# A change to a kernel

A Trainium2 kernel in raw Bass. Each change is traced through the code before it is run; then its result is given, and at the end why.

## The inputs

The reference program's inputs, by name, type and shape:

~~~text
x: float32 [32, 112, 256]
ctx_1024: float32 [32, 375, 256]
mask_BxS2_bk1: bool [32, 375]
L0_attn_q_a: float32 [16, 256, 64]
L0_attn_q_b: float32 [16, 64, 16]
L0_attn_k_a: float32 [16, 256, 64]
L0_attn_k_b: float32 [16, 64, 16]
L0_attn_v_w: float32 [256, 256]
L0_attn_v_b: float32 [256]
L0_attn_o_w: float32 [256, 256]
L0_attn_o_b: float32 [256]
L0_xattn_Wq: float32 [256, 512]
L0_xattn_Wkv: float32 [256, 1024]
L0_xattn_Wo: float32 [512, 256]
L0_xattn_ln_x_g: float32 [256]
L0_xattn_ln_x_b: float32 [256]
L0_xattn_ln_l_g: float32 [256]
L0_xattn_ln_l_b: float32 [256]
L0_xattn_ln_o_g: float32 [256]
L0_xattn_ln_o_b: float32 [256]
L0_ffn_router_w: float32 [256, 8]
L0_ffn_router_b: float32 [8]
L0_ffn_W1: float32 [8, 256, 128]
L0_ffn_b1: float32 [8, 128]
L0_ffn_W2: float32 [8, 128, 256]
L0_ffn_b2: float32 [8, 256]
L1_attn_W_DQ: float32 [256, 64]
L1_attn_W_UQ: float32 [64, 256]
L1_attn_W_QR: float32 [64, 128]
L1_attn_W_DKV: float32 [256, 64]
L1_attn_W_UK: float32 [64, 256]
L1_attn_W_UV: float32 [64, 256]
L1_attn_W_KR: float32 [256, 8]
L1_attn_W_O: float32 [256, 256]
L1_xattn_Wq: float32 [256, 256]
L1_xattn_Wk: float32 [256, 256]
L1_xattn_Wv: float32 [256, 256]
L1_xattn_Wo: float32 [256, 256]
L1_xattn_bo: float32 [256]
L1_ffn_wq: float32 [256, 256]
L1_ffn_wk: float32 [256, 256]
L1_ffn_wv: float32 [256, 256]
L1_ffn_wp: float32 [256, 256]
L1_ffn_wo: float32 [256, 256]
L1_ffn_ln1_g: float32 [256]
L1_ffn_ln1_b: float32 [256]
L1_ffn_ln2_g: float32 [256]
L1_ffn_ln2_b: float32 [256]
L1_ffn_sel_w: float32 [256, 32]
L1_ffn_keys: float32 [32, 256, 128]
L1_ffn_values: float32 [32, 128, 256]
~~~

## The kernel

This version passes the check below. Parts that the changes do not touch are left out, as marked.

~~~python
from contextlib import ExitStack
import numpy as np
import concourse.bass as bass
from concourse import mybir
F32 = mybir.dt.float32
U8 = mybir.dt.uint8
ACT = mybir.ActivationFunctionType
ALU = mybir.AluOpType
AX_X = mybir.AxisListType.X
P = 128
T = 112
D = 256
DC = D // P
H = 16
HD = D // H
SLOT = 32
HS = P // SLOT
HG = H // HS
S2 = 375
CC = 3
CK = S2 // CC
KQ = S2 + T
XH, XD = 8, 64
# ... lines 24 to 44 left out
REGION = TOKENS
# ... lines 46 to 112 left out
def bc(ap, axis, n):
    v = ap.unsqueeze(axis)
    shape = list(v.shape)
    shape[axis] = n
    return v.to_broadcast(shape)
class Chain:
    def __init__(self, eng, sem, once=None):
        self.eng, self.sem, self.once = eng, sem, once
# ... lines 121 to 142 left out
def over(eng, n, body, chain=None):
# ... lines 144 to 160 left out
def at_least(eng, sem, n):
    if not isinstance(n, int) or n > 0:
        eng.wait_ge(sem, n)
# ... lines 164 to 185 left out
def decoder(nc, t):
    NB = t["x"].shape[0]
    whole = ExitStack()
    with whole:
        def allocators(stack, tag):
            def sb(name, shape, dt=F32):
                return stack.enter_context(nc.sbuf_tensor(f"{tag}_{name}", shape, dt))
            def psum(name, shape=(P, 512)):
                return stack.enter_context(nc.psum_tensor(f"{tag}_{name}", list(shape), F32))
            sems = []
            def release():
                if sems:
                    nc.clear_and_free_semaphores(sems)
                    nc.all_engine_barrier()
            stack.callback(release)
            def sem(name):
                sems.append(nc.alloc_semaphore(f"{tag}_{name}"))
                return sems[-1]
            return sb, psum, sem
        sb, _, _ = allocators(whole, "g")
        X = sb("residual", [P, NB, D])
        C = sb("constants", [P, CONST_W])
        half = sb("minus_half", [P, 4])
        def const(name, parts=P):
            at, width = CONST[name]
            return C[0:parts, at:at + width]
        G = dict(NB=NB, X=X, constants=C, const=const, half=half, alloc=allocators, t=t)
        with ExitStack() as layer1:
            sb, _, sem = allocators(layer1, "d1")
            G["empty"], G["emptied"] = sb("empty", [P, D + 2]), sem("emptied")
            G["slots"] = nc.dram_tensor("expert_slots", [E1 * REGION + P, D + 2], F32).ap()
            G["replies"] = nc.dram_tensor("expert_replies", [TOKENS * K1 + P * TILES, D], F32).ap()
            G["slots0"] = nc.dram_tensor("first_slots", [E0 * REGION + P, D + 2], F32).ap()
            G["replies0"] = nc.dram_tensor("first_replies", [TOKENS * K0 + P * TILES0, D], F32).ap()
            G["emptied0"] = sem("emptied0")
            W1, ahead = layer1_weights(nc, G, layer1)
            with ExitStack() as ffn:
                M = first_weights(nc, G, ffn, W1)
                G["tables"] = dict(zero=[], loaded=sem("tables_loaded"))
                with ExitStack() as layer0:
                    W = load_layer0(nc, G, layer0, [M["everything"], ahead])
                    G["first"] = FirstDispatch(nc, G, layer0, M, W, W1)
# ... lines 228 to 235 stand in the diff
            routed_experts(nc, G, layer1, W1)
def rows_in_slots(w):
    return w.rearrange("(g a d) n -> a d g n", g=HG, a=HS)
def load_layer0(nc, G, stack, background):
    t, NB = G["t"], G["NB"]
    sb, _, sem = G["alloc"](stack, "w0")
    W = dict(wq=sb("wq", [P, DC, D]), wk=sb("wk", [P, DC, D]), wv=sb("wv", [P, DC, D]),
             wo=sb("wo", [P, DC, D]), vb=sb("vb", [P, DC]), ob=sb("ob", [P, D]),
             xq=sb("xq", [P, DC, 512]), xkv=sb("xkv", [P, DC, 1024]), xo=sb("xo", [P, 4, D]),
             lnx=sb("lnx", [P, 2, DC]), lnl=sb("lnl", [P, 2, DC]), lno=sb("lno", [P, 2, D]),
             ctx=[sb(f"ctx{i}", [P, CC, D]) for i in range(2)], mask=[sb(f"mask{i}", [P, S2], U8) for i in range(2)],
             ctx_loaded=[sem(f"ctx_loaded{i}") for i in range(2)], mask_loaded=[sem(f"mask_loaded{i}") for i in range(2)])
# ... lines 248 to 251 left out
    cross += [(W["lno"][:, i, :], t[f"L0_xattn_ln_o_{gb}"].partition_broadcast(P)) for i, gb in enumerate("gb")]
# ... lines 253 to 260 left out
    with ExitStack() as own:
        sbt, psum, sem = G["alloc"](own, "p0")
# ... lines 263 to 335 left out
def frames(eng, NB, body, chain=None, ahead=AHEAD, behind=BEHIND, turns=2, unroll=None):
# ... lines 337 to 354 left out
def attention(nc, G, stack, cfg):
    NB, const = G["NB"], G["const"]
    plan = cfg.plan
    U = plan.units
    sb, psum, sem = G["alloc"](stack, cfg.tag)
# ... lines 360 to 503 left out
        self.ahead, self.behind, self.turns, self.unroll = ahead, behind, turns, unroll
# ... lines 505 to 509 left out
class Timetable(Flow):
    def __init__(self, banks, steps, bankless, NB, turns, behind, grouped, until):
        super().__init__(banks, steps, bankless, ahead=NB, behind=behind, turns=turns)
        self.grouped, self.until, self.NB = grouped, until, NB
        self.spots = {}
        for e in range(NB + behind):
            for name in self.order:
                if self.due(name, e - self.age[name]):
                    self.spots[name, e - self.age[name]] = len(self.spots)
        self.n = -(-len(self.spots) // banks) * banks
    def due(self, name, b):
        if name in self.grouped and b % 4 != 3:
            return False
        return 0 <= b < self.until.get(name, self.NB)
    def spot_of(self, name, b):
        return self.spots[name, b], 0
def stream(nc, G, stack, cfg):
    NB, plan = G["NB"], cfg.plan
    sb, psum, sem = G["alloc"](stack, cfg.tag)
# ... lines 529 to 573 left out
        self.stats, self.mv = sb(f"stats{tag}", [P, 6]), sb(f"mv{tag}", [P, 2])
        self.var, self.rstd = sb(f"var{tag}", [P, 1]), sb(f"rstd{tag}", [P, 1])
        self.var_ready, self.rstd_ready = sem(f"var_ready{tag}"), sem(f"rstd_ready{tag}")
class Phase:
    pairs = False
    bounds = True
    scale = 1.0
# ... lines 581 to 583 left out
        self.nc, self.G, self.W = nc, G, W
        self.X, self.const = G["X"], G["const"]
        self.NB = G["NB"]
# ... lines 587 to 596 left out
    def allocate_norm(self, sb, sem, tag=""):
# ... lines 598 to 645 left out
    def ready(self, eng, name, b, claimed=None):
# ... lines 647 to 649 left out
    def ready_all(self, eng, names, b, claimed=None):
# ... lines 651 to 663 left out
        for _, name in last.values():
# ... lines 665 to 698 left out
class FirstDispatch:
# ... lines 700 to 702 left out
    PE = ("gT0", "gT1", "route", "rank")
# ... lines 704 to 706 left out
    def __init__(self, nc, G, stack, M, W, W1):
        self.nc, self.G, self.M = nc, G, M
        sb, _, _ = G["alloc"](stack, "d0")
        Q, E, K, NB = self.Q, E0, K0, G["NB"]
# ... lines 711 to 716 left out
        self.score, self.more, self.equal, self.run, self.again, self.taken, self.restart = (quarter("rv", 8 + i) for i in range(7))
# ... lines 718 to 721 left out
        self.stats = flat["ro"][:, 288:312].rearrange("p (q s) -> p q s", q=Q)
# ... lines 723 to 757 left out
    def pool(self, pool, name, b):
        gp = self.nc.gpsimd
        if name == "gpow":
            pool.wait_ge(self.var_ready, b // 4 + 1)
            gp.tensor_tensor(self.rstd[0:T, :], self.var[0:T, :], self.G["half"][0:T, 0:self.Q], ALU.pow).then_inc(self.rstd_ready, 1)
# ... lines 763 to 791 left out
                    ins = nc.tensor.matmul(bank[0:T, i * E:(i + 1) * E], self.xT[f][:, i * T:(i + 1) * T], self.M["route"][:, f, :],
                                           start=(f == 0), stop=(f == DC - 1))
# ... lines 794 to 813 left out
    def dve(self, dve, name, b, c, chain):
        nc, ring, phase, Q, E, K = self.nc, self.phase.ring, self.phase, self.Q, E0, K0
        X, g = self.G["X"], b // Q
        score, more, equal, run, again, taken = self.score, self.more, self.equal, self.run, self.again, self.taken
# ... lines 818 to 820 left out
        if name == "gstats":
            nc.vector.bn_stats(self.stats[0:T, b % Q, :], X[0:T, b, :]).then_inc(self.measured, 1)
# ... lines 823 to 846 left out
        elif name == "choose1":
# ... lines 848 to 860 left out
            chain.link(nc.vector.scalar_tensor_tensor(line(again), line(run), float(K), line(equal), ALU.is_le, ALU.mult))
            chain.link(nc.vector.tensor_tensor(more[0:T, :, :], more[0:T, :, :], again[0:T, :, :], ALU.add))
# ... lines 863 to 873 left out
        elif name == "choose2":
            c, _ = phase.plan.spot_of("rank", b)
# ... lines 876 to 880 left out
        elif name == "choose3":
# ... lines 882 to 889 left out
        elif name == "tag":
            self.landed(dve, b)
            dve.wait_ge(self.matched, g + 1)
            to = self.room(b)
            nc.vector.tensor_scalar(to[:, :, D], self.part("reply0", T)[:, 0:K], float(b * T * K), None, ALU.add)
            nc.vector.tensor_reduce(to[:, :, D + 1], self.match[0:T, b % Q, :, :], AX_X, ALU.add).then_inc(self.tagged, 1)
class LatentAttention(Phase):
    tag = "x0"
    scale = XD ** -0.5 * XD ** -0.5
# ... lines 899 to 911 stand in the diff
                              NB=self.NB, turns=2, behind=10, grouped=FirstDispatch.GROUPED, until=FirstDispatch.UNTIL)
    def allocate(self, sb, sem):
        self.norm, self.norm2 = self.allocate_norm(sb, sem), self.allocate_norm(sb, sem, "2")
        self.out_norm = self.allocate_norm(sb, sem, "3")
        self.cstats, self.cmv = sb("cstats", [P, CC, 6]), sb("cmv", [P, CC, 2])
        self.cvar, self.crstd = sb("cvar", [P, CC]), sb("crstd", [P, CC])
        self.cvar_ready, self.crstd_ready = sem("cvar_ready"), sem("crstd_ready")
        self.ctx, self.ctx_loaded = self.W["ctx"], self.W["ctx_loaded"]
        self.mask, self.mask_loaded = self.W["mask"], self.W["mask_loaded"]
        self.keep = sb("keep", [P, XK])
        self.xn, self.ctx_n = self.dispatch.spare, sb("ctx_n", [P, CC, D])
# ... lines 923 to 935 left out
        self.mask_used, self.set_up = sem("mask_used"), sem("set_up")
# ... lines 937 to 946 left out
    def pool_start(self, pool, chain):
        pool.memset(self.minus_one[:, :], -1.0).then_inc(self.power_ready, 1)
        pool.wait_ge(self.power_ready, 1)
        pool.memset(self.keep[:, S2:XK - 1], BIG).then_inc(self.set_up, 1)
        pool.memset(self.keep[:, XK - 1:XK], -BIG).then_inc(self.set_up, 1)
        pool.memset(self.kv[:, :, XK - 1:XK], 0.0).then_inc(self.set_up, 1)
# ... lines 953 to 1105 left out
    def act_start(self, act):
        self.arrived(act)
        act.wait_ge(self.set_up, 3)
        act.dma_start(self.G["slots"][E1 * REGION:E1 * REGION + P, :], self.G["empty"][:, :]).then_inc(self.G["emptied"], 16)
    def dve_start(self, dve, chain):
        self.arrived(dve)
        dve.wait_ge(self.set_up, 3)
    def dve(self, dve, name, b, par, c, body, chain):
        nc, ring, X = self.nc, self.ring, self.X
        ctx = self.ctx[par]
        if name in FirstDispatch.DVE:
            self.dispatch.dve(dve, name, b, c, chain)
        elif name == "stats":
            self.norm_stats(self.norm, X[0:T, b, :], chain)
            dve.wait_ge(self.ctx_loaded[par], loads(b, par))
# ... lines 1121 to 1171 left out
        elif name == "finish":
            project, at = self.plan.spot_of("project", b)
# ... lines 1174 to 1183 left out
def load_context(W, G, sp, batches, before_reuse=None):
    def load(b, par, before=None):
        if before is not None:
            before_reuse(before)
        sp.dma_start(W["ctx"][par][0:CK, :, :],
                     G["t"]["ctx_1024"][b].rearrange("(c p) d -> p c d", p=CK)).then_inc(W["ctx_loaded"][par], 16)
        sp.dma_start(W["mask"][par][0:T, :], G["t"]["mask"][b].partition_broadcast(T)).then_inc(W["mask_loaded"][par], 16)
# ... lines 1191 to 1280 left out
class CausalAttention(Streamed):
    tag = "a0"
    scale = HD ** -0.5
    def __init__(self, nc, G, W):
        super().__init__(nc, G, W)
        self.plan = Flow(4, [("stats", 0), ("scores", 2), ("f0", 3), ("k", 1), ("bound", 2), ("f1", 3), ("f2", 3), ("scale", 0),
                             ("top", 2), ("f3", 3), ("bias", 0), ("less", 2), ("onT", 4), ("q", 1), ("heads", 3), ("xT", 0),
                             ("v", 1), ("exp", 2), ("back", 3), ("project", 4)],
                         bankless=("stats", "scale", "bias", "scores", "bound", "top", "less", "exp"))
    def allocate(self, sb, sem):
# ... lines 1291 to 1300 left out
        self.xn_ready, self.set_up, self.x_biased = sem("xn_ready"), sem("set_up"), sem("x_biased")
        self.scored, self.bounded, self.topped = sem("scored"), sem("bounded"), sem("topped")
        self.lessened, self.exped = sem("lessened"), sem("exped")
    def sync(self, sp):
# ... lines 1305 to 1311 left out
        slots, empty = self.G["slots0"], self.G["empty"]
# ... lines 1313 to 1315 left out
        sp.dma_start(slots[E0 * REGION:E0 * REGION + P, :], empty[:, :]).then_inc(self.G["emptied0"], 16)
# ... lines 1317 to 1356 left out
    def act(self, act, name, b, par, c, body):
# ... lines 1358 to 1360 left out
        elif name == "q":
            bank = ring.take(act, c, body)
            for p in range(2):
                ins = nc.scalar.activation(self.q[par][:, p, :, :].rearrange("p f t -> p (f t)"), bank[:, 0:DC * T], ACT.Copy,
                                           scale=self.const("parity")[:, p:p + 1])
# ... lines 1366 to 1368 left out
        elif name == "v":
            if isinstance(b, int) and b == 0:
                act.wait_ge(self.set_up, 2)
            self.copy_out(act, c, body, self.v[par][0:T, :, 0:HD],
                          lambda bank: bank[0:T, 0:D].rearrange("t (h d) -> t h d", h=H))
        elif name == "exp":
            act.wait_ge(self.lessened, b + 1)
            self.reuse(act, "f3", b)
            nc.scalar.activation(self.probs[0:T, :, :], self.held[0:T, :, :], ACT.Exp, scale=self.scale).then_inc(self.exped, 1)
# ... lines 1378 to 1390 left out
    def dve(self, dve, name, b, par, c, body, chain):
# ... lines 1392 to 1396 left out
        elif name == "scale":
            self.reuse(dve, "xT", b)
            self.norm_scale(dve, self.norm, b, self.xn[0:T, :], X[0:T, b, :]).then_inc(self.xn_ready, 1)
            if isinstance(b, int) and b == 0:
                for i in range(2):
                    nc.vector.memset(self.v[i][:], 1.0).then_inc(self.set_up, 1)
        elif name == "bias":
            nc.vector.tensor_tensor(X[0:T, b, :], X[0:T, b, :], self.W["ob"][0:T, :], ALU.add).then_inc(self.x_biased, 1)
        elif name == "bound":
            dve.wait_ge(self.scored, b + 1)
            at_least(dve, self.exped, b)
            nc.vector.scalar_tensor_tensor(
                self.held[0:T, :, :].rearrange("t (j i) k -> t j (i k)", j=HS),
                self.scores[0:T, :].rearrange("t (j c) -> t j c", c=512)[:, :, 0:4 * T], -BIG,
                bc(self.const("keep0", T), 1, HS), ALU.max, ALU.min).then_inc(self.bounded, 1)
# ... lines 1412 to 1420 left out
        elif name == "project":
            dve.wait_ge(self.x_biased, b + 1)
            self.dve_project(dve, b, c, body)
class RotaryAttention(Streamed):
    tag = "a1"
    scale = 24 ** -0.5
    def __init__(self, nc, G, W):
        super().__init__(nc, G, W)
        self.plan = Flow(4, [("stats", 0), ("scores", 2), ("turnk", 1), ("onT", 4), ("scale", 0), ("q", 1), ("heads", 3),
                             ("bound", 2), ("kc", 1), ("xT", 0), ("turnq", 1), ("v", 1), ("c", 0), ("kr", 0), ("exp", 2),
                             ("project", 4), ("back", 3)])
    def allocate(self, sb, sem):
# ... lines 1433 to 1435 left out
        self.c, self.kr, self.q_raw = sb("c", [P, T]), sb("kr", [P, T]), sb("q_raw", [P, HG, T])
        self.q_plain, self.q_turned = sb("q_plain", [P, HG, T]), sb("q_turned", [P, HG, T])
        self.kr_plain, self.kr_turned = sb("kr_plain", [P, T]), sb("kr_turned", [P, T])
        self.q = [sb(f"q{i}", [P, HG, T]) for i in range(2)]
        self.k = [sb(f"k{i}", [P, HG, T]) for i in range(2)]
        self.v = [sb(f"v{i}", [P, H, SLOT]) for i in range(2)]
        self.clipped = sb("clipped", [P, HS, HG * T])
        self.probsT = [sb(f"probsT{i}", [P, HS, HG * T]) for i in range(2)]
        self.xn_ready, self.q_ready = sem("xn_ready"), sem("q_ready")
        self.set_up, self.scored, self.clipped_ready, self.exped = sem("set_up"), sem("scored"), sem("clipped_ready"), sem("exped")
    def sync(self, sp):
# ... lines 1447 to 1452 stand in the diff
    def dve_start(self, dve, chain):
        pass
    def pool(self, pool, name, b, par, chain):
        if name == "stats":
            self.norm_power(pool, self.norm, b)
    def pe(self, pe, name, b, par, c, body):
        nc, ring, W = self.nc, self.ring, self.W
        if name == "scores":
            pe.wait_ge(self.q_ready, b + 1)
            self.ready(pe, "kc", b)
            at_least(pe, self.clipped_ready, b)
            for g in range(HG):
# ... lines 1465 to 1479 left out
        elif name in ("q", "kc"):
# ... lines 1481 to 1483 left out
            for g in range(HG):
# ... lines 1485 to 1487 left out
        elif name in ("turnq", "turnk"):
# ... lines 1489 to 1491 left out
            ring.filled(nc.tensor.matmul(bank[:, 0:src.shape[1]], self.const("turnA"), src, start=True, stop=True), c)
# ... lines 1493 to 1509 left out
    def act(self, act, name, b, par, c, body):
# ... lines 1511 to 1518 left out
        elif name == "v":
            if isinstance(b, int) and b == 0:
                act.wait_ge(self.set_up, 2)
            self.copy_out(act, c, body, self.v[par][0:T, :, 0:HD],
                          lambda bank: bank[0:T, 0:D].rearrange("t (h d) -> t h d", h=H))
        elif name == "exp":
            act.wait_ge(self.clipped_ready, b + 1)
            self.nc.scalar.activation(self.probsT[par][0:T, :, :], self.clipped[0:T, :, :], ACT.Exp,
                                      scale=self.scale).then_inc(self.exped, 1)
# ... lines 1528 to 1531 left out
    def dve(self, dve, name, b, par, c, body, chain):
        nc, ring, X, const = self.nc, self.ring, self.X, self.const
        if name == "stats":
            self.norm_stats(self.norm, X[0:T, b, :], chain)
        elif name == "scale":
            self.reuse(dve, "xT", b)
            self.norm_scale(dve, self.norm, b, self.xn[0:T, :], X[0:T, b, :]).then_inc(self.xn_ready, 1)
            if isinstance(b, int) and b == 0:
                for i in range(2):
                    nc.vector.memset(self.v[i][:], 1.0).then_inc(self.set_up, 1)
        elif name == "bound":
            dve.wait_ge(self.scored, b + 1)
            at_least(dve, self.exped, b)
            nc.vector.scalar_tensor_tensor(self.clipped[0:T, :, :],
                                           self.scores[0:T, :].rearrange("t (a c) -> t a c", c=512)[:, :, 0:HG * T], -80.0,
                                           bc(const("keep1T", T), 1, HS), ALU.max, ALU.min).then_inc(self.clipped_ready, 1)
        elif name == "turnq":
            bank = ring.take(dve, c, body)
            chain.link(nc.vector.tensor_tensor(self.q_plain[:], self.q_raw[:], bc(const("cosA"), 1, HG), ALU.mult))
            ring.freed(nc.vector.tensor_tensor(self.q_turned[:], bank[:, 0:HG * T].rearrange("p (g t) -> p g t", g=HG),
                                               bc(const("sinA"), 1, HG), ALU.mult), c)
            ring.emptied(dve, c, body)
            nc.vector.tensor_tensor(self.q[par][:], self.q_turned[:], self.q_plain[:], ALU.add).then_inc(self.q_ready, 1)
        elif name == "turnk":
            bank = ring.take(dve, c, body)
            chain.link(nc.vector.tensor_tensor(self.kr_plain[:, :], self.kr[:, :], const("cosA"), ALU.mult))
            ring.freed(nc.vector.tensor_tensor(self.kr_turned[:, :], bank[:, 0:T], const("sinA"), ALU.mult), c)
# ... lines 1559 to 1561 left out
        elif name == "kc":
            bank = ring.take(dve, c, body)
            ring.freed(nc.vector.tensor_tensor(self.k[par][:], bank[:, 0:HG * T].rearrange("p (g t) -> p g t", g=HG),
                                               bc(self.kr_turned[:, :], 1, HG), ALU.add), c)
        elif name == "back":
            self.dve_back(dve, b, c, body, chain)
        elif name == "project":
            self.dve_project(dve, b, c, body)
class ContextAttention(Streamed):
    tag = "x1"
    scale = HD ** -0.5
    def __init__(self, nc, G, W):
        super().__init__(nc, G, W)
        self.plan = Flow(4, [("g0", 3), ("h0", 3), ("headsB", 5), ("g1", 3), ("h1", 3), ("k0", 1), ("stats", 0),
                             ("tr0", 4), ("v0", 2), ("scale", 0), ("q", 1), ("tr1", 4), ("back0", 5), ("back1", 5),
                             ("k1", 1), ("g2", 3), ("h2", 3), ("onT", 5), ("ctx0", 0), ("g3", 3), ("ctx1", 0), ("h3", 3),
                             ("xT", 0), ("v1", 2), ("rope", 1), ("tr2", 4), ("v2", 2), ("put", 3), ("project", 5),
                             ("headsA", 4)],
                         bankless=("tr0", "tr1", "tr2", "g0", "h0", "g1", "h1", "g2", "h2", "g3", "h3", "rope", "stats", "scale"),
                         ahead=8, behind=5, turns=3, unroll=12)
    def allocate(self, sb, sem):
# ... lines 1583 to 1589 stand in the diff
        self.kq_part, self.kq = sb("kq_part", [P, DC, KQ]), sb("kq", [P, DC, KQ])
        self.slots = [sb(f"slots{i}", [P, HG, KQ]) for i in range(N)]
        self.v = [sb(f"v{i}", [P, CC, H, SLOT]) for i in range(N)]
# ... lines 1593 to 1599 stand in the diff
        self.flipped_ready, self.exped = sem("flipped_ready"), sem("exped")
        self.place_ready = sem("place_ready")
    def sync(self, sp):
        NB, ctx = self.NB, self.G["t"]["ctx_1024"]
        def load(b, par):
            sp.dma_start(self.ctx[par][0:CK, :, :],
                         ctx[b].rearrange("(c p) d -> p c d", p=CK)).then_inc(self.ctx_loaded, 16)
        def place(b, par):
            sp.wait_ge(self.place_ready, b + 1)
            for half in range(2):
# ... lines 1610 to 1621 stand in the diff
        pass
    def pe_start(self, pe):
        pass
    def dve_start(self, dve, chain):
        pass
    def place_half(self, eng, half, par):
        for r in range(2):
            for a in range(HS):
# ... lines 1630 to 1651 stand in the diff
    def pe(self, pe, name, b, par, c, body):
        nc, ring, W = self.nc, self.ring, self.W
        slots = self.slots[par]
        if name in ("g0", "g1", "g2", "g3", "h0", "h1", "h2", "h3"):
# ... lines 1656 to 1663 stand in the diff
                ins = nc.tensor.matmul(self.scores[0:T, 512 * a:512 * a + S2], slots[slot, g, S2:KQ], slots[slot, g, 0:S2],
                                       start=True, stop=True)
            ins.then_inc(self.scored[half], 1)
        elif name == "put":
            bank = ring.claim(pe, c, body)
            pe.wait_ge(self.wide_ready, b + 1)
            for g in range(HG):
                ins = nc.tensor.transpose(bank[:, g * T:(g + 1) * T], self.top_wide[0:T, g, :],
                                          self.const("ident", T)[:, 0:T])
            ring.filled(ins, c)
        elif name[0:2] == "tr":
# ... lines 1675 to 1678 left out
            for g in range(HG):
                for a in range(HS):
                    slot = slice(SLOT * a, SLOT * (a + 1))
                    ins = nc.tensor.matmul(self.scores[0:CK, 512 * a + g * T:512 * a + (g + 1) * T],
                                           slots[slot, g, i * CK:(i + 1) * CK], self.q[slot, g, :], start=True, stop=True)
            ins.then_inc(self.flipped_ready, 1)
        elif name in ("ctx0", "ctx1"):
            f = int(name[3])
            bank = ring.claim(pe, c, body)
            if f == 0:
                pe.wait_ge(self.ctx_loaded, 16 * (b + 1))
            for i in range(CC):
                ins = nc.tensor.transpose(bank[:, i * CK:(i + 1) * CK], self.ctx[par][0:CK, i, f * P:(f + 1) * P],
                                          self.const("ident", CK)[:, 0:CK])
# ... lines 1693 to 1697 left out
        elif name in ("k0", "k1"):
            bank = ring.claim(pe, c, body)
            g = int(name[1])
            if g == 0:
                self.ready_all(pe, ("ctx0", "ctx1"), b, c)
            for f in range(DC):
                ins = nc.tensor.matmul(bank[:, 0:S2], W["ck"][:, f, g * P:(g + 1) * P], self.ctxT[par][:, f, :],
# ... lines 1705 to 1709 left out
        elif name in ("headsA", "headsB"):
            bank = ring.claim(pe, c, body)
            pe.wait_ge(self.exped, (b + 1) * CC)
# ... lines 1713 to 1715 left out
            for g in range(2):
                for i in range(CC):
                    for a in range(HS):
                        h = HS * (first + g) + a
                        ins = nc.tensor.matmul(bank[SLOT * a:SLOT * (a + 1), g * T:(g + 1) * T], self.v[par][0:CK, i, h, :],
                                               self.probsT[0:CK, i, a, (first + g) * T:(first + g + 1) * T],
                                               start=(i == 0), stop=(i == CC - 1))
            ring.filled(ins, c)
        elif name in ("back0", "back1"):
# ... lines 1725 to 1727 left out
            for g in range(2):
                ins = nc.tensor.transpose(bank[0:T, g * P:(g + 1) * P],
                                          self.heads_raw[:, (first + g) * T:(first + g + 1) * T], self.const("ident"))
            ring.filled(ins, c)
        elif name == "onT":
            bank = ring.claim(pe, c, body)
            self.ready_all(pe, ("back0", "back1"), b, c)
            for f in range(DC):
                ins = nc.tensor.transpose(bank[:, f * T:(f + 1) * T],
                                          self.normed[0:T, f * 8:(f + 1) * 8, :].rearrange("t h d -> t (h d)"),
                                          self.const("ident", T)[:, 0:T])
            ring.filled(ins, c)
        elif name == "project":
            self.pe_project(pe, b, c, body, W["co"])
    def act(self, act, name, b, par, c, body):
        if name in ("ctx0", "ctx1"):
            self.copy_out(act, c, body, self.ctxT[par][:, int(name[3]), :], lambda bank: bank[:, 0:S2])
        elif name == "xT":
            self.copy_out(act, c, body, self.xT[:].rearrange("p f t -> p (f t)"), lambda bank: bank[:, 0:DC * T])
        elif name == "q":
            at_least(act, self.turned, b)
            self.copy_out(act, c, body, self.kq_raw[:, :, S2:KQ], lambda bank: bank[:, 0:DC * T].rearrange("p (g t) -> p g t", g=DC))
        elif name in ("k0", "k1"):
            if name == "k0":
                at_least(act, self.turned, b)
            self.copy_out(act, c, body, self.kq_raw[:, int(name[1]), 0:S2], lambda bank: bank[:, 0:S2])
            if name == "k1":
                self.ready_all(act, ("q", "k0", "k1"), b)
                for i in range(2):
# ... lines 1757 to 1764 stand in the diff
            i = int(name[2])
            act.wait_ge(self.flipped_ready, b * CC + i + 1)
            if i == 0:
                self.reuse(act, "headsB", b)
            self.nc.scalar.activation(self.probsT[0:CK, i, :, :],
                                      self.scores[0:CK, :].rearrange("t (a c) -> t a c", c=512)[:, :, 0:HG * T], ACT.Exp,
                                      scale=self.scale).then_inc(self.exped, 1)
        elif name in ("headsA", "headsB"):
# ... lines 1773 to 1777 left out
    def bank_free(self, pe, name, b):
        if name[0] in "gh":
            g = int(name[1])
            at_least(pe, self.maxed["gh".index(name[0])], b * HG + g)
            at_least(pe, self.exped, (b - 1) * CC + (2 if g > 1 else 0))
        else:
            i = int(name[2])
            at_least(pe, self.exped, b * CC + i)
            n = (b + 1) * HG + (HG if i == 2 else 2)
            for half in range(2):
                pe.wait_ge(self.maxed[half], min(n, self.NB * HG) if isinstance(b, int) else n)
    def dve(self, dve, name, b, par, c, body, chain):
        nc, ring, X, const = self.nc, self.ring, self.X, self.const
        if name == "stats":
            self.norm_stats(self.norm, X[0:T, b, :], chain)
        elif name == "scale":
            self.reuse(dve, "xT", b)
            self.norm_scale(dve, self.norm, b, self.xn[0:T, :], X[0:T, b, :]).then_inc(self.xn_ready, 1)
            nc.vector.tensor_tensor(X[0:T, b, :], X[0:T, b, :], self.W["cb"][0:T, :], ALU.add).then_inc(self.x_biased, 1)
        elif name in ("g0", "g1", "g2", "g3", "h0", "h1", "h2", "h3"):
            g, half = int(name[1]), "gh".index(name[0])
            dve.wait_ge(self.scored[half], b * HG + g + 1)
            nc.vector.tensor_reduce(self.top[0:T, g, 2 * half:2 * half + 2],
# ... lines 1801 to 1808 stand in the diff
                wide = self.top_wide[0:T, :, :].rearrange("t g (a s) -> t g a s", s=SLOT)[:, :, :, HD]
                nc.vector.tensor_scalar(wide, self.top[0:T, :, :], -1.0, None, ALU.mult).then_inc(self.wide_ready, 1)
        elif name == "rope":
            self.ready_all(dve, ("q", "k0", "k1"), b)
            nc.vector.tensor_tensor(self.kq_part[:], self.kq_raw[:], bc(const("cosX"), 1, DC), ALU.mult)
            dve.wait_ge(self.swapped, 32 * (b + 1))
            at_least(dve, self.slotted, 256 * b)
            chain.link(nc.vector.tensor_tensor(self.kq[:], self.kq_swapped[:], bc(const("sinX"), 1, DC), ALU.mult))
            nc.vector.tensor_tensor(self.kq[:], self.kq[:], self.kq_part[:], ALU.add).then_inc(self.turned, 1)
        elif name == "put":
            bank = ring.take(dve, c, body)
            at_least(dve, self.flipped_ready, b * CC)
            ring.freed(nc.vector.tensor_tensor(self.q[:], bank[:, 0:HG * T].rearrange("p (g t) -> p g t", g=HG),
                                               self.slots[par][:, :, S2:KQ], ALU.add), c)
# ... lines 1823 to 1832 left out
        elif name == "project":
            dve.wait_ge(self.x_biased, b + 1)
            self.dve_project(dve, b, c, body)
class Dispatch:
    Q, CHOSEN, SENT, ROOMS = 4, 28, 24, 3
    GROUPED = ("gnorm", "gpow", "gscale", "gT0", "gT1", "route", "choose1", "rank", "choose2", "choose3")
    UNTIL = {**dict.fromkeys(GROUPED + ("gstats",), CHOSEN), **dict.fromkeys(("tag", "gcopy", "gs0", "gs1", "gs2", "gs3"), SENT)}
    PE = ("gT0", "gT1", "route", "rank")
    ACT = ("gT0", "gT1", "route", "gcopy")
    DVE = ("gstats", "gnorm", "gscale", "choose1", "choose2", "choose3", "tag")
    POOL = ("gpow", "gs0", "gs1", "gs2", "gs3")
    def __init__(self, nc, G, layer1, W1):
        self.nc, self.G = nc, G
        sb, _, _ = G["alloc"](layer1, "d2")
        Q, E, t = self.Q, E1, G["t"]
        self.route, self.ln = sb("route", [P, DC, E]), sb("ln", [P, 2, DC])
# ... lines 1849 to 1856 left out
        self.again, self.taken = quarter("cb", 0), quarter("cb", 1)
# ... lines 1858 to 1871 left out
        self.stats, self.mv = sb("gstats", [P, Q, 6]), sb("gmv", [P, Q, 2])
# ... lines 1873 to 1896 left out
    def pool(self, pool, name, b):
        gp = self.nc.gpsimd
        if name == "gpow":
            pool.wait_ge(self.var_ready, b // 4 + 1)
            gp.tensor_tensor(self.rstd[0:T, :], self.var[0:T, :], self.G["half"][0:T, 0:self.Q], ALU.pow).then_inc(self.rstd_ready, 1)
# ... lines 1902 to 1939 left out
    def act(self, act, name, b, c):
        nc, ring, Q = self.nc, self.phase.ring, self.Q
        g = b // Q
        if name in ("gT0", "gT1"):
# ... lines 1944 to 1947 left out
            ring.freed(nc.scalar.activation(self.xT[f], bank[:, 0:Q * T], ACT.Identity, bias=self.ln[:, 1, f:f + 1],
                                            scale=self.ln[:, 0, f:f + 1]), c)
# ... lines 1950 to 1958 left out
    def dve(self, dve, name, b, c, chain):
        nc, ring, phase, Q, E, K = self.nc, self.phase.ring, self.phase, self.Q, E1, K1
        S, g = self.G["S2"], b // Q
        score, more, equal, run, again, taken = self.score[g % 2], self.more[g % 2], self.equal, self.run, self.again, self.taken
# ... lines 1963 to 1965 left out
        if name == "gstats":
            phase.ready(dve, "project", b)
            nc.vector.bn_stats(self.stats[0:T, b % Q, :], S[0:T, b, :]).then_inc(self.measured, 1)
# ... lines 1969 to 2030 left out
class RelativeAttention(Streamed):
    tag = "r1"
    scale = HD ** -0.5
# ... lines 2034 to 2036 left out
        self.plan = Timetable(4, [("stats", 0), ("q", 1), ("scores", 3), ("gs0", 12), ("add", 3), ("scale", 0), ("f0", 4),
                                  ("top", 3), ("k", 1), ("f1", 4), ("gT0", 6), ("f2", 4), ("gT1", 6), ("f3", 4),
                                  ("onT", 5), ("again", 0), ("less", 3), ("gs1", 12), ("route", 6), ("rank", 7),
                                  ("pos0", 1), ("copy0", 1), ("heads", 4), ("project", 5), ("choose1", 6), ("choose2", 7),
                                  ("choose3", 8), ("gstats", 5), ("gnorm", 5), ("gpow", 5), ("tag", 11), ("xT", 0),
                                  ("pos1", 1), ("gs2", 12), ("back", 4), ("gscale", 5), ("copy1", 1), ("exp", 3),
# ... lines 2043 to 2047 left out
    def allocate(self, sb, sem):
        self.allocate_end(sb, sem)
        N = self.plan.turns
# ... lines 2051 to 2068 left out
        self.xn_ready, self.set_up, self.scored, self.added = sem("xn_ready"), sem("set_up"), sem("scored"), sem("added")
        self.topped, self.lessened, self.exped = sem("topped"), sem("lessened"), sem("exped")
        self.dispatch.allocate(self, sb, sem)
    def sync(self, sp):
# ... lines 2073 to 2084 left out
        N = self.plan.turns
# ... lines 2086 to 2097 left out
    def pool(self, pool, name, b, par, chain):
        n, gp = self.norm, self.nc.gpsimd
        if name == "stats":
# ... lines 2101 to 2104 left out
            gp.tensor_tensor(self.square[0:T, :], n.rstd[0:T, :], n.rstd[0:T, :], ALU.mult).then_inc(self.powered, 1)
            pool.wait_ge(self.powered, b * 3 + 1)
            gp.tensor_tensor(self.square[0:T, :], self.square[0:T, :], n.mv[0:T, 1:2], ALU.mult).then_inc(self.powered, 1)
            pool.wait_ge(self.powered, b * 3 + 2)
            gp.tensor_tensor(self.square[0:T, :], self.square[0:T, :], self.eps[0:T, :], ALU.add).then_inc(self.powered, 1)
# ... lines 2110 to 2121 left out
    def pe(self, pe, name, b, par, c, body):
# ... lines 2123 to 2129 left out
        elif name == "scores":
            self.ready(pe, "k", b)
            pe.wait_ge(self.positioned[1], b + 2 if not isinstance(b, int) else min(b + 2, self.NB))
# ... lines 2133 to 2168 left out
    def act(self, act, name, b, par, c, body):
# ... lines 2170 to 2179 left out
        elif name == "v":
            if isinstance(b, int) and b == 0:
                act.wait_ge(self.set_up, self.plan.turns)
# ... lines 2183 to 2191 left out
        elif name == "exp":
            act.wait_ge(self.lessened, b + 1)
            self.reuse(act, "f3", b)
            nc.scalar.activation(self.probs[0:T, :, :], self.biased[0:T, :, :], ACT.Exp, scale=self.scale).then_inc(self.exped, 1)
# ... lines 2196 to 2203 left out
    def dve(self, dve, name, b, par, c, body, chain):
# ... lines 2205 to 2209 left out
        elif name == "again":
# ... lines 2211 to 2213 left out
            if isinstance(b, int) and b == 0:
                for i in range(self.plan.turns):
                    nc.vector.memset(self.v[i][:], 1.0).then_inc(self.set_up, 1)
# ... lines 2217 to 2244 left out
def layer1_weights(nc, G, stack):
    t = G["t"]
    sb, _, sem = G["alloc"](stack, "w1")
# ... lines 2248 to 2252 left out
    R = 64
# ... lines 2254 to 2259 left out
    slots = [(heads(W["aq"], 0, R)[:, :, 0:HD], t["L1_attn_W_UQ"].rearrange("r (h d) -> r h d", h=H)),
# ... lines 2261 to 2275 left out
def run_attention(nc, G, kind, W):
    with ExitStack() as stack:
        (stream if isinstance(kind, type) and issubclass(kind, (Streamed, LatentAttention)) else attention)(nc, G, stack, kind(nc, G, W))
def first_weights(nc, G, stack, W1):
    t = G["t"]
    sb, _, sem = G["alloc"](stack, "e0")
# ... lines 2282 to 2294 left out
def first_experts(nc, G, M, W1, ahead):
    NB, X, const = G["NB"], G["X"], G["const"]
    E, K, Q, R, N = E0, K0, 4, 8, 6
# ... lines 2298 to 2300 left out
    slots, replies, spare = G["slots0"], G["replies0"], E * REGION
    weights, b2, part = M["weights"], M["b2"], there.part
    with ExitStack() as stack:
        sb, psum, sem = G["alloc"](stack, "m0")
# ... lines 2305 to 2324 left out
        gathered, added, positions = [sem(f"gathered{i}") for i in range(N)], sem("added"), sem("positions")
# ... lines 2326 to 2328 left out
        def _(sp):
            sp.wait_ge(tabled, 2)
            for j in range(TILES0):
# ... lines 2332 to 2340 left out
                sp.dma_start(rows[:, s, :], slots[bass.ds(firsts[s], P), :]).then_inc(loaded[s], 16)
# ... lines 2342 to 2430 left out
        def _(act):
# ... lines 2432 to 2445 left out
            def reply(j):
# ... lines 2447 to 2449 left out
                nc.scalar.activation(rows[:, R + j % R, 0:D], bank[j % 2][:, 0:D], ACT.Copy,
                                     scale=rows[:, j % R, D + 1:D + 2]).then_inc(reply_ready, 1)
# ... lines 2452 to 2457 left out
        def _(dve):
# ... lines 2459 to 2507 left out
            for i in range(NB // 2):
                dve.wait_ge(gathered[i % N], 16 * (i // N + 1))
                view = X[0:T, 2 * i:2 * i + 2, :]
                chain.link(nc.vector.tensor_tensor(view, view, pairs[0:T, i % N, :, 0:D], ALU.add))
                nc.vector.tensor_tensor(view, view, pairs[0:T, i % N, :, D:2 * D], ALU.add).then_inc(added, 1)
def routed_experts(nc, G, layer1, W1):
    t, NB, X, S, const = G["t"], G["NB"], G["X"], G["S2"], G["const"]
    E, K, Q = E1, K1, 4
# ... lines 2516 to 2519 left out
    R = 12
    slots, replies, spare = G["slots"], G["replies"], E * REGION
    with ExitStack() as stack:
        sb, psum, sem = G["alloc"](stack, "m1")
        weights, route, ln = sb("weights", [P, E, 512]), there.route, there.ln
# ... lines 2525 to 2527 left out
        stats = sb("stats", [P, Q, 6])
# ... lines 2529 to 2535 left out
        again, held, taken = quarter("rk", 0), there.held, quarter("rk", 3)
# ... lines 2537 to 2568 left out
        def _(sp):
# ... lines 2570 to 2573 left out
            for j in range(TILES):
# ... lines 2575 to 2583 left out
                sp.dma_start(rows[:, s, :], slots[bass.ds(firsts[s], P), :]).then_inc(loaded[s], 16)
# ... lines 2585 to 2669 left out
        def _(act):
# ... lines 2671 to 2678 left out
            for f in range(DC):
                act.wait_ge(turned, f + 1)
                nc.scalar.activation(xT[:, f, :], bank[f][:, 0:Q * T], ACT.Identity, bias=ln[:, 1, f:f + 1],
                                     scale=ln[:, 0, f:f + 1]).then_inc(xT_ready, 1)
# ... lines 2683 to 2691 left out
            def reply(j):
# ... lines 2693 to 2695 left out
                nc.scalar.activation(rows[:, R + j % R, 0:D], bank[j % 2][:, 0:D], ACT.Copy,
                                     scale=rows[:, j % R, D + 1:D + 2]).then_inc(reply_ready, 1)
# ... lines 2698 to 2843 left out
~~~

## The check

Each version is built for the chip and then run in the instruction-level simulator with its race detector on. The run must end, and the outputs must be finite and agree with the reference within bounds. A version can fail by a data race, a semaphore race, a deadlock, NaN or inf, wrong values, a read of memory that it has not written, or a refusal by the build. The simulator fills memory that was never written with NaN and refuses most reads of bytes that still belong to an earlier tile. The race detector takes semaphore waits and drains, with what follows from them, as order. Queue order serves between TensorE's matmuls and transposes, except in the row-tile case below; on another engine it does not order a compute instruction's write after an earlier compute instruction's read, whatever the distance. It also counts as data races, when nothing orders them, two engines on one PSUM bank and 32-partition quadrant, reads included; two matmuls from different row tiles of one tiling mode into one bank and quadrant; and two Pool instructions in which different Q7 cores both read or both write the same 16 partitions, the cores being counted from each operand's start partition. A wait on an engine's compute instruction covers its earlier compute instructions. Most reads of SBUF or PSUM bytes last written under another tensor's name are refused, padding included.

## Change 1, to the kernel above

~~~diff
--- before.py
+++ after.py
@@ -228,8 +228,11 @@
                     run_attention(nc, G, CausalAttention, W)
                     run_attention(nc, G, LatentAttention, W)
                     first_experts(nc, G, M, W1, ahead)
-            run_attention(nc, G, RotaryAttention, W1)
-            run_attention(nc, G, ContextAttention, W1)
+            with ExitStack() as both:
+                sb, _, sem = allocators(both, "c1")
+                G["contexts"], G["context_loaded"] = [sb(f"context{i}", [P, CC, D]) for i in range(3)], sem("context_loaded")
+                run_attention(nc, G, RotaryAttention, W1)
+                run_attention(nc, G, ContextAttention, W1)
             G["S2"] = allocators(layer1, "l1")[0]("stream2", [P, NB, D])
             G["dispatch"] = Dispatch(nc, G, layer1, W1)
             run_attention(nc, G, RelativeAttention, W1)
@@ -899,13 +902,14 @@
     def __init__(self, nc, G, W):
         super().__init__(nc, G, W)
         self.dispatch = G["first"]
-        self.plan = Timetable(4, [("s0", 2), ("s1", 2), ("heads0", 3), ("k0", 1), ("k1", 1), ("s2", 2), ("heads1", 3), ("q0", 1),
-                                  ("n0", 2), ("q1", 1), ("n1", 2), ("f0", 2), ("v0", 1), ("f1", 2), ("f2", 2), ("f3", 2),
-                                  ("n2", 2), ("stats", 0), ("gscale", 4), ("s3", 2), ("k2", 1), ("v1", 1), ("gT0", 4), ("k3", 1),
-                                  ("n3", 2), ("gs0", 10), ("v2", 1), ("gT1", 4), ("f4", 2), ("f5", 2), ("again", 0), ("project", 3),
-                                  ("route", 5), ("f6", 2), ("f7", 2), ("scale", 0), ("rank", 6), ("choose2", 6), ("finish", 3),
-                                  ("v3", 1), ("ctx0", 0), ("ctx1", 0), ("lat", 0), ("gstats", 3), ("gnorm", 3), ("gpow", 3),
-                                  ("choose1", 5), ("choose3", 6), ("tag", 9), ("gcopy", 9), ("gs1", 10)],
+        self.plan = Timetable(4, [("s0", 2), ("s1", 2), ("heads0", 3), ("k0", 1), ("k1", 1), ("s2", 2), ("heads1", 3),
+                                  ("q0", 1), ("f0", 2), ("gs0", 10), ("n0", 2), ("n1", 2), ("v0", 1), ("f1", 2), ("f2", 2),
+                                  ("s3", 2), ("f3", 2), ("k2", 1), ("n2", 2), ("v1", 1), ("v2", 1), ("f4", 2), ("gscale", 4),
+                                  ("n3", 2), ("stats", 0), ("f5", 2), ("rank", 6), ("gT0", 4), ("gs1", 10), ("gT1", 4),
+                                  ("again", 0), ("k3", 1), ("project", 3), ("route", 5), ("v3", 1), ("f6", 2), ("choose2", 6),
+                                  ("q1", 1), ("scale", 0), ("finish", 3), ("ctx0", 0), ("f7", 2), ("ctx1", 0), ("gstats", 3),
+                                  ("lat", 0), ("gnorm", 3), ("gpow", 3), ("choose3", 6), ("tag", 9), ("gcopy", 9),
+                                  ("choose1", 5)],
                               bankless=("stats", "again", "scale", "finish", "s0", "s1", "s2", "s3", "n0", "n1", "n2", "n3",
                                         "gstats", "gnorm", "gpow", "gscale", "choose1", "choose2", "choose3", "tag", "gcopy",
                                         "gs0", "gs1"),
@@ -1447,6 +1451,10 @@
         late = self.W["late"]
         for dst, src in late["loads"]:
             sp.dma_start(dst, src).then_inc(late["loaded"], 16)
+        for b, context in enumerate(self.G["contexts"]):
+            at_least(sp, self.G["context_loaded"], 16 * b)
+            sp.dma_start(context[0:CK, :, :], self.G["t"]["ctx_1024"][b].rearrange("(c p) d -> p c d", p=CK)).then_inc(
+                self.G["context_loaded"], 16)
         sp.wait_ge(late["loaded"], 16 * len(late["loads"]))
     def act_start(self, act):
         pass
@@ -1583,7 +1591,7 @@
         self.norm = self.allocate_norm(sb, sem)
         self.allocate_end(sb, sem)
         N = self.plan.turns
-        self.ctx = [sb(f"ctx{i}", [P, CC, D]) for i in range(N)]
+        self.ctx = self.G["contexts"]
         self.ctxT = [sb(f"ctxT{i}", [P, DC, S2]) for i in range(N)]
         self.xn, self.xT = sb("xn", [P, D]), sb("xT", [P, DC, T])
         self.kq_raw, self.kq_swapped = sb("kq_raw", [P, DC, KQ]), sb("kq_swapped", [P, DC, KQ])
@@ -1593,7 +1601,7 @@
         self.top, self.top_wide = sb("top", [P, HG, HS]), sb("top_wide", [P, HG, P])
         self.q = sb("q", [P, HG, T])
         self.probsT = sb("probsT", [P, CC, HS, HG * T])
-        self.ctx_loaded, self.swapped, self.slotted = sem("ctx_loaded"), sem("swapped"), sem("slotted")
+        self.ctx_loaded, self.swapped, self.slotted = self.G["context_loaded"], sem("swapped"), sem("slotted")
         self.xn_ready, self.x_biased, self.turned, self.set_up = sem("xn_ready"), sem("x_biased"), sem("turned"), sem("set_up")
         self.wide_ready = sem("wide_ready")
         self.scored, self.maxed = [sem(f"scored{i}") for i in range(2)], [sem(f"maxed{i}") for i in range(2)]
@@ -1610,12 +1618,11 @@
                 self.place_half(sp, half, par)
         def body(e, par):
             N = self.plan.turns
-            if not isinstance(e, int) or e + 1 < NB:
+            if not isinstance(e, int) or N <= e + 1 < NB:
                 self.ready(sp, "ctx0", e)
                 load(e + 1, (par + 1) % N)
             if not isinstance(e, int) or 0 <= e - 1 < NB:
                 place(e - 1, (par - 1) % N)
-        load(0, 0)
         frames(sp, NB - 1, body, ahead=self.plan.ahead - 1, behind=self.plan.behind + 1,
                turns=self.plan.turns, unroll=self.plan.unroll)
     def act_start(self, act):
@@ -1630,22 +1637,24 @@
                 src = 64 * half + 8 * (HS * r + a)
                 dst = SLOT * a + 8 * half
                 eng.dma_start(self.slots[par][dst:dst + 8, r::2, :], self.kq[src:src + 8, :, :]).then_inc(self.slotted, 16)
-    def set_up_tiles(self, pool):
+    def set_up_tiles(self, i):
         gp = self.nc.gpsimd
-        for i in range(self.plan.turns):
-            gp.tensor_copy(self.slots[i][:, :, 0:S2], bc(bc(self.const("row16"), 1, HG)[:, :, 0], 2, S2)).then_inc(self.set_up, 1)
-            gp.memset(self.slots[i][:, :, S2:KQ], 0.0).then_inc(self.set_up, 1)
-            gp.memset(self.v[i][:], 1.0).then_inc(self.set_up, 1)
-        gp.memset(self.top_wide[:], 0.0).then_inc(self.set_up, 1)
+        gp.tensor_copy(self.slots[i][:, :, 0:S2], bc(bc(self.const("row16"), 1, HG)[:, :, 0], 2, S2)).then_inc(self.set_up, 1)
+        gp.memset(self.slots[i][:, :, S2:KQ], 0.0).then_inc(self.set_up, 1)
+        gp.memset(self.v[i][:], 1.0).then_inc(self.set_up, 1)
+        if i == 0:
+            gp.memset(self.top_wide[:], 0.0).then_inc(self.set_up, 1)
+    def tiles_set_up(self, eng, b):
+        if isinstance(b, int) and b < self.plan.turns:
+            eng.wait_ge(self.set_up, 3 * (b + 1) + 1)
     def pool(self, pool, name, b, par, chain):
         if name == "stats":
             self.norm_power(pool, self.norm, b)
-            if isinstance(b, int) and b == 0:
-                self.set_up_tiles(pool)
+            if isinstance(b, int) and 1 <= b <= self.plan.turns:
+                self.set_up_tiles(b - 1)
         elif name == "rope":
             pool.wait_ge(self.turned, b + 1)
-            if isinstance(b, int) and b == 0:
-                pool.wait_ge(self.set_up, 3 * self.plan.turns + 1)
+            self.tiles_set_up(pool, b)
             if not isinstance(b, int) or b > 2:
                 pool.wait_ge(self.flipped_ready, CC * (b - 2))
             pool.sem_inc(self.place_ready, 1)
@@ -1656,8 +1665,7 @@
             g, half = int(name[1]), "gh".index(name[0])
             if name == "g0":
                 pe.wait_ge(self.slotted, 256 * (b + 1))
-                if isinstance(b, int) and b == 0:
-                    pe.wait_ge(self.set_up, 3 * self.plan.turns + 1)
+                self.tiles_set_up(pe, b)
             self.bank_free(pe, name, b)
             for a in range(2 * half, 2 * half + 2):
                 slot = slice(SLOT * a, SLOT * (a + 1))
@@ -1757,8 +1765,7 @@
                     act.dma_start(self.kq_swapped[64 * i:64 * (i + 1), :, :],
                                   self.kq_raw[64 * (1 - i):64 * (2 - i), :, :]).then_inc(self.swapped, 16)
         elif name in ("v0", "v1", "v2"):
-            if isinstance(b, int) and b == 0:
-                act.wait_ge(self.set_up, 3 * self.plan.turns + 1)
+            self.tiles_set_up(act, b)
             self.copy_out(act, c, body, self.v[par][0:CK, int(name[1]), :, 0:HD],
                           lambda bank: bank[0:CK, 0:D].rearrange("t (h d) -> t h d", h=H))
         elif name[0:2] == "tr":
@@ -1801,8 +1808,7 @@
                                     self.scores[0:T, 1024 * half:1024 * (half + 1)].rearrange("t (a c) -> t a c", c=512)[:, :, 0:S2],
                                     AX_X, ALU.max).then_inc(self.maxed[half], 1)
             if name == "h3":
-                if isinstance(b, int) and b == 0:
-                    dve.wait_ge(self.set_up, 3 * self.plan.turns + 1)
+                self.tiles_set_up(dve, b)
                 for half in range(2):
                     dve.wait_ge(self.maxed[half], b * HG + HG)
                 self.reuse(dve, "put", b)
~~~

### Trace

1. The hunks, in order.
- `decoder`: an ExitStack `both` allocates three `[P, CC, D]` tiles and the semaphore `context_loaded`, open across RotaryAttention and ContextAttention.
- `LatentAttention.__init__`: the Timetable's stages are reordered.
- `RotaryAttention.sync`: three context loads are issued.
- `ContextAttention.allocate`: `ctx` and `ctx_loaded` become the shared ones.
- `ContextAttention.sync`: `load(0, 0)` goes, and loads start at batch `N`.
- `set_up_tiles`, `tiles_set_up`, `pool`: setup runs per tile after "stats" of b = 1..3.
- Waits on `set_up` in PE "g0", ACT "v", DVE "h3" and Pool "rope" become per-batch.

2. Space and lifetime of `both`. A context tile takes 3·256·4 = 3072 B per partition, so three take 9216 B. ContextAttention used to own the same 9216 B, so its sum does not change. Rotary gains them. Its printed large tiles are `clipped` 7168, `probsT` 14336, `q_raw`/`q_plain`/`q_turned` 5376, `q` and `k` 7168, and `v` 4096, near 38 KB. ContextAttention's printed ones are `probsT` 21504, `slots` 23376, `v` 18432, four `kq` tiles 15584, `ctxT` 9000 and `ctx` 9216, near 97 KB in the same enclosing scopes. Rotary plus 9216 is the smaller by a wide margin. Rotary's `release` clears only its own list, so `context_loaded` keeps its value into the next phase.

3. Context loads in Rotary. `at_least(sp, ..., 16 * b)`: b=0 has no wait, b=1 waits 16, b=2 waits 32. Each DMA is issued only after the previous one gave its full 16, so no two of these three loads are in flight together on one semaphore, where, by the Trainium skill's DMA page, one DMA's completions can fill the count meant for another. The final value is 48. Could the third load still be in flight when ContextAttention starts? PE "ctx0" waits `16 * (b + 1)`: 16, 32, 48 for batches 0 to 2, so each read is covered. Rows 0:CK are written and rows 0:CK are read, under the same tensor.

4. Loads in `ContextAttention.sync`. N = 3. At e=0 and e=1 the condition `N <= e + 1` is false; at e=2 it holds: `ready(sp, "ctx0", 2)`, then `load(3, 0)`. ctx0 of batch 2 follows a PE wait on 48, so increment 49 cannot come before any earlier wait is met. Buffer 0 was last read by ctx1 of batch 0, which PE issued before ctx0 of batch 2, and a wait on an engine's compute instruction covers its earlier compute instructions. The static part is 7 frames, so a symbolic `e` is at least 7 and needs no lower bound. The last load is NB−1, at e = NB−2, with no batch skipped.

5. Setup counts. `set_up_tiles(0)` gives 3 plus `top_wide`, so 4; tile 1 brings 7; tile 2 brings 10. `tiles_set_up(eng, b)` waits 3(b+1)+1 = 4, 7, 10. Can 4 be reached before `top_wide` is done? All increments come from Pool; each core takes instructions in order and an instruction completes when all eight cores are done, so the fourth increment is `top_wide`'s. The memsets and copies are the former instructions on the same SBUF operands.

6. Could a wait on `set_up` come before its producer? Pool runs "stats" b=e, then "rope" b=e−1. At e=1: stats 1, tile 0, then rope 0 waiting 4. At e=2: tile 1, then rope 1 waiting 7. At e=3: tile 2, then rope 2 waiting 10. ACT "v" has age 2: b=0 at e=2, b=1 at e=3, b=2 at e=4, each a frame after its tile. PE "g0" and DVE "h3" have age 3, later still. Pool's new work at e=1 stands behind `norm_power` of batch 1, which needs DVE "stats" at e=1. DVE by then has run stages of ages 0 and 1 only, none waiting on `set_up`. DVE "rope" 1 at e=2 waits `slotted` 256; `place(0)` needs `place_ready` 1, from Pool's rope 0 at e=1. No cycle. Symbolic batches begin after 8 static frames, where the highest age is 5; b ≤ 2 at ages up to 3 ends at e=5.

7. Tile ownership. `place` writes `slots[par]` after `place_ready`, which Pool raises after waiting for that tile's setup. PE "g0" waits for both `slotted` and the setup; "tr" and "heads" of the same batch follow it on PE. ACT's copies into `v[par]` follow ACT's own wait, and the ones column is covered by PE's. DVE's write to `top_wide` follows its wait for 4 at h3. For b ≥ 3 the tiles are reused after these waits on the same engines.

8. The Timetable. Names and ages: s0–s3, n0–n3 and f0–f7 at 2; k0–k3, v0–v3, q0, q1 at 1; heads, project, finish, gstats, gnorm, gpow at 3; gscale, gT at 4; route, choose1 at 5; rank, choose2, choose3 at 6; tag, gcopy at 9; gs at 10; the rest at 0. Both lists have the same ones. These same-frame producers still lead: project before finish, finish before gstats, gstats before gnorm before gpow, gscale before gT0, route before choose1, rank before choose2 before choose3, stats before again before scale, both heads before f0, q1 before scale, k3 and v3 before ctx0. `spot_of` looks names up, so finish and choose2 follow the new spots.

9. Banks held across stages. In a frame with rank, the banked stages after it are k3, project, v3, f6; f6 is the fourth after and takes rank's bank, which choose2 frees. choose2 now stands after f6. Likewise in a route frame: project, route, v3, f6, q1, so q1 takes project's bank, which finish frees, and finish stands after q1. Does this lock? Only if DVE itself empties f6 or q1, or waits for work that stands behind them, before choose2 or finish. If ACT empties them and DVE waits for nothing behind them, PE merely waits while DVE advances. In the same way f0 now precedes n0; this blocks only if one engine must serve f0, or work behind it, before making its input. The Latent act and dve branches that decide it are left out, so no fault can be read from the print.

10. Weighing. The load and setup hunks close numerically. The riskiest new access is PE's read of the shared contexts loaded in the previous phase, closed by `pe.wait_ge(self.ctx_loaded, 16 * (b + 1))` on a semaphore that outlives Rotary. The remaining risk is a deadlock through f6, q1 or f0 in the reordered Timetable, which no printed line establishes. The forecast is a pass.

Verdict before the run: it passes the check (chance of passing: 75 in 100).

### Result

The version passed the check. It also gave the right result on a Trainium2 chip.

## Why change 1 passed

A near version failed with a semaphore race:

~~~text
SemaphoreRace: PE (I-18793) waits for semaphore $105 c1_context_loaded >= 16, which can be met by SP (I-16917) (incremented it to 16) and also by SP (I-16919) (incremented it to 48): on hardware the wait may pass after either.
~~~

From that version to this one:

~~~diff
--- before.py
+++ after.py
@@ -1453,4 +1453,5 @@
             sp.dma_start(dst, src).then_inc(late["loaded"], 16)
         for b, context in enumerate(self.G["contexts"]):
+            at_least(sp, self.G["context_loaded"], 16 * b)
             sp.dma_start(context[0:CK, :, :], self.G["t"]["ctx_1024"][b].rearrange("(c p) d -> p c d", p=CK)).then_inc(
                 self.G["context_loaded"], 16)
~~~

The easiest place to break is the new prefetch in `RotaryAttention.sync`. Three DMAs all count on `context_loaded`, and ContextAttention's PE reads that count batch by batch through `pe.wait_ge(self.ctx_loaded, 16 * (b + 1))`.

The line that keeps it right is `at_least(sp, self.G["context_loaded"], 16 * b)`. Load 0 goes at once, load 1 is issued after 16, load 2 after 32. So 16 can only mean that `contexts[0]` has landed, 32 the second and 48 the third.

The near version lacks only that line. Its message says that PE's wait for 16 "can be met by SP (I-16917)" and "also by SP (I-16919) (incremented it to 48)"; these are likely the first and third loads. With all three in flight, the count of 16 does not name a load. The Trainium skill's DMA page gives the reason: a DMA runs on up to 16 engines that finish independently and each add to the semaphore (for a DMA issued from SP the sequencer adds the rest of the 16 at once), so two DMAs sharing a semaphore can fill the count before the first has landed. PE could then transpose a context still partly unwritten. No chip run of that version is shown.

Later loads stay ordered: `N <= e + 1` starts them at `load(3, 0)`, behind `self.ready(sp, "ctx0", e)` with e = 2, and PE's ctx0 of batch 2 waits for 48.

The trace in hindsight. Step 3 decided it: waits of none, 16 and 32 before the three loads, a final 48, and the skill's rule on transfers sharing a semaphore. Step 4 correctly carries this on to `load(3, 0)`.

Step 10 is incomplete in crediting the closing only to "`pe.wait_ge(self.ctx_loaded, 16 * (b + 1))` on a semaphore that outlives Rotary". The near version differs only by SP's line, so it has that same wait, and it raced at 16; the wait closes the read only together with SP's `at_least`, which step 3 had named.

"The static part is 7 frames" in step 4 and "8 static frames" in step 6 rest on the left-out body of `frames`. Step 9's open question of a lock rests on left-out stage code; the completed runs settle it for the tested configuration, as they do the space sum of step 2.

To carry over. When loads are moved ahead so that several DMAs count on one semaphore and the reader waits for them load by load (16, 32, 48), check that each load is issued only after the full count of the loads before it, or after the reader's wait for that count has passed. The reader's own wait does not show which load filled the count.
